# Pipelined transformer block: cross-attention, causal self-attention and gated four-expert feed-forward

A Trainium2 kernel in raw Bass, and a series of changes to it. Each change is traced through the code, then its result is given.

The kernel takes 64 sequences in 16 groups of four through four pipelined parts: `N` (first norm and queries/keys), `A` (cross-attention), `B` (self-attention) and `M` (experts). At step `t` these parts work on groups `t+1`, `t`, `t-1` and `t-2`; `RAMP` and `TAIL` are unrolled around the `Fori` loop. Every engine walks the same `SCHEDULE` and issues only its own share of each entry. The eight PSUM banks rotate through `RINGS`, ordered by the counting semaphores `filled` and `drained`. The Scalar engine writes full-precision queries or keys to `whole`, the Vector engine splits them into high and low parts, and the sync engine passes these through DRAM scratch into the stacked operands `qd` and `kst`, with a semaphore count for every handover.

## The inputs

The reference program's inputs, by name, type and shape:

~~~text
x: float32 [64, 128, 128]
ctx_768: float32 [64, 120, 96]
g_xattn: float32 [1]
g_ffn: float32 [1]
L0_xattn_Wq: float32 [128, 128]
L0_xattn_bq: float32 [128]
L0_xattn_Wk: float32 [96, 128]
L0_xattn_bk: float32 [128]
L0_xattn_Wv: float32 [96, 128]
L0_xattn_bv: float32 [128]
L0_xattn_Wo: float32 [128, 128]
L0_xattn_bo: float32 [128]
L0_ffn_n1_w: float32 [128]
L0_ffn_n2_w: float32 [128]
L0_ffn_wq: float32 [128, 128]
L0_ffn_wk: float32 [128, 128]
L0_ffn_wv: float32 [128, 128]
L0_ffn_wo: float32 [128, 128]
L0_ffn_qn_w: float32 [8]
L0_ffn_kn_w: float32 [8]
L0_ffn_gate_w: float32 [4, 128]
L0_ffn_e0_up: float32 [256, 128]
L0_ffn_e0_down: float32 [128, 256]
L0_ffn_e1_w1: float32 [256, 128]
L0_ffn_e1_w2: float32 [256, 128]
L0_ffn_e1_down: float32 [128, 256]
L0_ffn_e2_l1: float32 [256, 128]
L0_ffn_e2_l2: float32 [256, 256]
L0_ffn_e2_l3: float32 [256, 256]
L0_ffn_e2_l4: float32 [128, 256]
L0_ffn_e3_down: float32 [128, 128]
L0_ffn_e3_up: float32 [256, 128]
L0_ffn_e3_out: float32 [128, 256]
~~~

## The kernel

This version passes the check below. Parts that the changes do not touch are left out, as marked.

~~~python
from contextlib import ExitStack
import numpy as np
import concourse.bass as bass
from concourse import mybir
F32 = mybir.dt.float32
BF16 = mybir.dt.bfloat16
F32R = mybir.dt.float32r
ALU = mybir.AluOpType
ACT = mybir.ActivationFunctionType
AX = mybir.AxisListType
P = 128
SEQS = 64
KV = 120
DC = 96
H = 16
HD = 8
E = 4
HID = 256
KEEP = 32
UP = P - KEEP
G = 4
NG = SEQS // G
TOK = G * P
CT = G * KV
HT = 4
NT = H // HT
VW = HD + 1
SPLIT = 3
HIGH_LOW = {"q": (0, 1, 0), "k": (0, 0, 1)}
LN_EPS = 1e-5
RMS_EPS = 1.1920929e-07
SCALE = float(HD) ** -0.5
MASKED = -1e30
F32_MAX = float(np.finfo(np.float32).max)
WCOLS = [("Wq", P), ("Wk", P), ("Wv", P), ("Wo", P), ("wqk", 2 * P), ("wv", P), ("wo", UP), ("gate", P),
# ... lines 36 to 38 left out
VCOLS = ["bq", "bk", "n1", "n2", "qn", "kn", "gx", "gf"]
ROWS = ["bv", "bo"]
M_FILLS = [("e1_w1", 0), ("e1_w2", 0), ("e1_w1", 1), ("e1_w2", 1), ("e2_l1", 0), ("e2_l1", 1), ("e0_up", 0), ("e0_up", 1),
           ("down", 1), ("e2_l2", 0), ("e2_l2", 1), ("down", 0), ("e3_down", 0), ("e2_l3", 0), ("e2_l3", 1),
           ("e3_up", 0), ("e3_up", 1), ("down", 2), ("down", 3)]
HID_AT = {"e1": 0, "e2_l1": 2, "e0_up": 4, "e2_l2": 0, "e3_down": 4, "e2_l3": 2, "e3_up": 0}
DOWN_OF = {0: "e0_up", 1: "e1", 2: "e2_l3", 3: "e3_up"}
RINGS = {"s1": ["s1a", "s1b"], "s2": ["s2a", "s2b"], "x": ["xa", "xb"],
         "pvA": ["pv"], "pvB": ["pv", "s1a"], "tA": ["t"], "tB": ["t", "s1b"]}
BANKS = ["s1a", "s1b", "s2a", "s2b", "xa", "xb", "pv", "t"]
S1B_EARLY = 6
def first_scores():
    a, b = ([(p, "s1", (b, c), "s1") for b in range(G) for c in range(NT)] for p in "AB")
    fills = [("M", "fill", f, "x") for f in M_FILLS]
    between = {
        0: [("M", "squares", 0, None), ("B", "roots", 0, None)],
        1: [("B", "v", 0, "x"), ("M", "norm", 0, None)],
        2: [("B", "scale", 0, None), ("A", "v", 0, "x")],
        3: [("M", "copy", 0, None), ("B", "copy", 0, None), ("B", "qT", 0, "x"), ("B", "kT", 0, "x")],
        4: [("M", "xfT", 0, "x"), ("B", "norm", 0, None)],
        5: [("M", "logits", 0, "x"), fills.pop(0), ("A", "base", 0, None)],
        6: [fills.pop(0)],
        7: [fills.pop(0)],
        8: [fills.pop(0), ("M", "gates", 0, None)],
    }
    for i in range(9, len(a)):
# ... lines 65 to 69 left out
    for i, fill in enumerate(fills):
        s += [fill] + (b[i + S1B_EARLY - len(fills):i + S1B_EARLY - len(fills) + 1] if i >= len(fills) - S1B_EARLY else [])
    return s + [("M", "store", 0, None)]
def second_scores():
    tiles = [(p, b, c) for p in "AB" for b in range(G) for c in range(NT)]
    left = [("B", "s1", (b, c), "s1") for b in range(G) for c in range(NT)][S1B_EARLY:]
    later = {i: [tile] for i, tile in enumerate(left)}
    later[len(left)] = [("B", "mT", 0, "x")]
    later[2].append(("N", "load", 0, None))
    later[3].append(("N", "norm", 0, None))
    later[12] = [("N", "xT", 0, "x")]
    later[14] = [("N", "q", 0, "x")]
    later[16] = [("N", "k", 0, "x")]
    later[17] = [("N", "stacks", 0, None)]
    for i, (p, b, c) in enumerate(tiles):
        later.setdefault(i + 2, []).append((p, "pv", (b, c), "pv" + p if c == NT - 1 else None))
        if c == NT - 1:
            later.setdefault(i + 4, []).append((p, "oT", b, "t" + p))
            later.setdefault(i + 5, []).append((p, "nT", b, "x"))
            later.setdefault(i + 6, []).append((p, "wo", b, "x"))
    n = G * NT + 5
    later[n + 1].append(("A", "stats", 0, None))
    later[n + 4].append(("A", "norm", 0, None))
    later[n + 6].append(("A", "hT", 0, "x"))
    for b in range(G):
        later[n + 7 + b].append(("A", "qk", b, "x"))
    later[n + 10].append(("A", "squares", 0, None))
    s = []
    for i in range(len(tiles) + 6):
        if i < len(tiles):
            p, b, c = tiles[i]
            s.append((p, "s2", (b, c), "s2"))
        s += later.get(i, [])
    return s + [("B", "out", 0, None)]
def schedule_of_a_step():
    return first_scores() + second_scores()
SCHEDULE = schedule_of_a_step()
def bank_of_each_use():
    at, out = dict.fromkeys(RINGS, 0), {}
    for part, work, index, ring in SCHEDULE:
        if ring:
            out[part, work, index] = RINGS[ring][at[ring] % len(RINGS[ring])]
            at[ring] += 1
    return out
BANK = bank_of_each_use()
def uses_before(parts, key=None):
    n = dict.fromkeys(BANKS, 0)
    for part, work, index, ring in SCHEDULE:
        if (part, work, index) == key:
            break
        if ring and part in parts:
            n[BANK[part, work, index]] += 1
    return n
PARTS = "NABM"
RAMP = [(-1, "N"), (0, "NA"), (1, "NAB")]
LOOP = (2, NG - 1)
TAIL = [(NG - 1, "ABM"), (NG, "BM"), (NG + 1, "M")]
class Step:
# ... lines 128 to 144 left out
    def group(self, part):
        return self.t + 1 - PARTS.index(part)
    def first(self, part):
        return self.parts != PARTS and self.group(part) == 0
    def fills(self, *key):
        return self.base[BANK[key]] + self.before[key] + 1
    def drains(self, sources, fill=None):
        uses = {}
        for key in sources:
            uses[BANK[key]] = max(uses.get(BANK[key], 0), self.before[key] + 1)
        if fill is not None:
            uses[BANK[fill]] = max(uses.get(BANK[fill], 0), self.before[fill])
        pairs = [(bank, self.base[bank] + n) for bank, n in uses.items()]
        return [(bank, n) for bank, n in pairs if not isinstance(n, int) or n > 0]
def run_steps(engine, step):
    for t, parts in RAMP:
        step(Step(t, parts))
    with engine.Fori(*LOOP) as t:
        step(Step(t, PARTS))
    for t, parts in TAIL:
        step(Step(t, parts))
def build(nc, x, ctxT, weights, vcols, rows, out):
    ctx = ExitStack()
    with ctx:
        def sb(name, shape, dt=F32):
            return ctx.enter_context(nc.sbuf_tensor(name, shape, dt))
        def sem(name):
            return ctx.enter_context(nc.semaphore(name))
        psum = {b: ctx.enter_context(nc.psum_tensor(f"ps_{b}", [P, 512], F32)) for b in BANKS}
        filled = {b: sem(f"filled_{b}") for b in BANKS}
        drained = {b: sem(f"drained_{b}") for b in BANKS}
        W = sb("W", [P, sum(n for _, n in WCOLS)])
# ... lines 177 to 185 left out
        gx, gf = tg[:, 0:1], tg[:, 1:2]
        qns = sb("qns", [P, 1])
        bqs = sb("bqs", [P, 1])
        gxbo = sb("gxbo", [P, P])
        identf = sb("identf", [P, P])
        identb = sb("identb", [P, P], BF16)
        neg_half = sb("neg_half", [P, G])
        rms_eps = sb("rms_eps", [P, G])
        one = sb("one", [P, 1])
        lower = sb("lower", [P, E * E])
        above = sb("above", [P, 1, P], BF16)
        xt, xn, x1, xy, x2, ym = (sb(n, [P, G, P]) for n in ("xt", "xn", "x1", "xy", "x2", "ym"))
        hb = sb("hb", [P, G, P])
        ctT = sb("ctT", [DC, CT])
        xnT, xfT = (sb(n, [P, TOK]) for n in ("xnT", "xfT"))
        hT = sb("hT", [P, TOK])
        keys = {"A": KV, "B": P}
        whole = sb("whole", [P, TOK])
        xf = sb("xf", [P, G, P])
        split = {o: sb("split_" + o, [P, 2, TOK], F32R) for o in "qk"}
        scratch = {p + o: nc.dram_tensor(f"scratch_{p}{o}", [P * SPLIT, TOK], F32, kind="Internal").ap() for p in "AB" for o in "qk"}
        qTb = {p: sb("qTb" + p, [P, TOK], BF16) for p in "AB"}
        kTb = {p: sb("kTb" + p, [P, G * keys[p]], BF16) for p in "AB"}
        qd = {p: sb("qd" + p, [P, HT, NT, TOK], F32R) for p in "AB"}
        kst = {p: sb("kst" + p, [P, NT, G * keys[p]], F32R) for p in "AB"}
        kd = {p: sb("kd" + p, [P, H, G * keys[p]], BF16) for p in "AB"}
        V = {p: sb("V" + p, [P, G, H, VW]) for p in "AB"}
        mpad = {p: sb("mpad" + p, [P, P]) for p in "AB"}
        mneg = {p: mpad[p][:, 0:G * H].rearrange("p (j c b) -> p j c b", j=HT, c=NT) for p in "AB"}
        mTr = {p: sb("mT" + p, [G * H, P], F32R) for p in "AB"}
        qk = sb("qk", [P, G, 2 * P])
        rden = sb("rden", [P, H])
        on = sb("on", [P, P])
        onT = sb("onT", [P, P])
        hid = sb("hid", [P, 6, TOK])
        sq = sb("sq", [P, G, 2 * P])
        sqM = hid[:, 2].rearrange("p (b d) -> p b d", b=G)
# ... lines 223 to 234 left out
        cmp = sb("cmp", [P, 2, G, E, E])
        gates = sb("gates", [P, G, E])
        const_loaded = sem("const_loaded")
        setup_dve, setup_pool, setup_act = sem("setup_dve"), sem("setup_pool"), sem("setup_act")
        setup_pool_chain = sem("setup_pool_chain")
        x_loaded, ctx_loaded, stored = sem("x_loaded"), sem("ctx_loaded"), sem("stored")
        kd_loaded = {p: sem("kd_loaded" + p) for p in "AB"}
        stacks_loaded = {p: sem("stacks_loaded" + p) for p in "AB"}
        m_loaded = {p: sem("m_loaded" + p) for p in "AB"}
        cast_ready = {p: sem("cast_ready" + p) for p in "AB"}
        split_ready = {o: sem("split_ready_" + o) for o in "qk"}
        split_stored = {o: sem("split_stored_" + o) for o in "qk"}
        a_stats, a_rstd, xn_ready, x1_base = (sem(n) for n in ("a_stats", "a_rstd", "xn_ready", "x1_base"))
        x1_copied, b_stats, b_pow, b_rs, hb_ready = (sem(n) for n in ("x1_copied", "b_stats", "b_pow", "b_rs", "hb_ready"))
        x2_ready, sq_ready, hs_ready, root_ready, hr_ready, qk_ready = (sem(n) for n in ("x2_ready", "sq_ready", "hs_ready", "root_ready", "hr_ready", "qk_ready"))
        y_ready = sem("y_ready")
        m_sq, m_ms, m_r, xf_ready, y_copied = (sem(n) for n in ("m_sq", "m_ms", "m_r", "xf_ready", "y_copied"))
        gate_step, gate_exp, silu_tanh = (sem(n) for n in ("gate_step", "gate_exp", "silu_tanh"))
        rden_ready = {p: sem("rden_ready" + p) for p in "AB"}
        GROUP_KD, GROUP_STACKS, GROUP_M, USE_STORED = 16 * H, 16 * 2 * HT, 16 * HT, 16 * SPLIT
        def uses_of_split(st, part):
            g = st.group(part)
            if part == "N":
                return 0 if st.first("N") else 2 * g - 1
            return min(2 * g + 2, 2 * NG - 1) if isinstance(g, int) else 2 * g + 2
        SETUP_DVE, SETUP_POOL, SETUP_ACT = 1, 1, 1
        GATE_STEPS = 16
        block = ctx.enter_context(nc.Block())
        @block.sync
        def _(sp):
            sp.dma_start(W[:], weights).then_inc(const_loaded, 16)
            sp.dma_start(vc[:], vcols).then_inc(const_loaded, 16)
            sp.dma_start(rw[:], rows).then_inc(const_loaded, 16)
            def store_split(st, part, to, o):
                n, g = uses_of_split(st, part), st.group(part)
                if not st.first(part):
                    sp.wait_ge(stacks_loaded[to], g * GROUP_STACKS)
                sp.wait_ge(split_ready[o], n * 2 + 2)
                width = G * keys[to] if o == "k" else TOK
                rows3 = scratch[to + o].rearrange("(p s) t -> p s t", s=SPLIT)
                for s in range(SPLIT):
                    sp.dma_start(rows3[:, s, 0:width], split[o][:, HIGH_LOW[o][s], 0:width].bitcast(F32)).then_inc(split_stored[o], 16)
            def load_stacks(st, part, to):
                n = uses_of_split(st, part)
                sp.wait_ge(split_stored["q"], n * USE_STORED + USE_STORED)
                sp.wait_ge(split_stored["k"], n * USE_STORED + USE_STORED)
                rows = HD * SPLIT
                for j in range(HT):
                    at = slice(32 * j, 32 * j + rows)
                    q, k = (scratch[to + o].rearrange("(c j r) t -> j r c t", j=HT, r=rows)[j] for o in "qk")
                    sp.dma_start(qd[to][at, j, :, :].bitcast(F32), q).then_inc(stacks_loaded[to], 16)
                    sp.dma_start(kst[to][at, :, :].bitcast(F32), k[:, :, 0:G * keys[to]]).then_inc(stacks_loaded[to], 16)
            def load_block_diagonal_keys(st, part, to):
                sp.wait_ge(cast_ready[to], st.group(part) * 2 + 2)
                for h in range(H):
                    r = slice(h * HD, h * HD + HD)
                    sp.dma_start(kd[to][r, h, :], kTb[to][r, :]).then_inc(kd_loaded[to], 16)
            def step(st):
                for part, work, index in st.works:
                    g = st.group(part)
                    if (part, work) == ("N", "load"):
                        if not st.first("N"):
                            sp.wait_ge(xn_ready, g)
                            sp.wait_ge(x1_base, g)
# ... lines 299 to 312 left out
                        store_split(st, "B", "B", "k")
                        load_stacks(st, "B", "B")
                    elif work == "mT":
                        sp.wait_ge(drained[BANK[part, "mT", 0]], st.fills(part, "mT", 0))
                        for j in range(HT):
                            row = 32 * j + HD * SPLIT
                            sp.dma_start(qd[part][row:row + 1, j, :, :].rearrange("p c (b q) -> p (c b) q", b=G).bitcast(F32),
                                         mTr[part][j * NT * G:(j + 1) * NT * G, :].bitcast(F32)).then_inc(m_loaded[part], 16)
            sp.wait_ge(setup_pool, SETUP_POOL)
            sp.wait_ge(setup_dve, SETUP_DVE)
            run_steps(sp, step)
        @block.gpsimd
        def _(pool):
            chain = [0]
            def link(ins):
                chain[0] += 1
                ins.then_inc(setup_pool_chain, 1)
                pool.wait_ge(setup_pool_chain, chain[0])
            link(pool.memset(identf[:], 0.0))
            link(pool.affine_select(out=identf[:], in_=identf[:], compare_op=ALU.not_equal, fill=1.0, base=0,
                                    pattern=[[-1, P]], channel_multiplier=1))
            link(pool.tensor_copy(identb[:], identf[:]))
            link(pool.memset(above[:], 0.0))
            link(pool.affine_select(out=above[:], in_=above[:], compare_op=ALU.is_ge, fill=MASKED, base=0,
                                    pattern=[[0, 1], [-1, P]], channel_multiplier=1))
            link(pool.memset(neg_half[:], -0.5))
            link(pool.memset(rms_eps[:], RMS_EPS))
            link(pool.memset(one[:], 1.0))
            link(pool.memset(lower[:], 0.0))
            for e in range(E):
                if e:
                    link(pool.memset(lower[:, e * E:e * E + e], 1.0))
            pool.wait_ge(setup_act, SETUP_ACT)
            link(pool.tensor_tensor(gxbo[:], bo, gx.to_broadcast([P, P]), ALU.mult))
            pool.memset(V["A"][:, :, :, HD:VW], 1.0)
            link(pool.memset(V["B"][:, :, :, HD:VW], 1.0))
            pool.memset(rB[:], 0.0).then_inc(setup_pool, 1)
            pool.wait_ge(setup_pool, 1)
            ones = one[:].rearrange("p (a b) -> p a b", a=1).to_broadcast([P, G, P])
            def step(st):
                for part, work, index in st.works:
# ... lines 354 to 360 left out
                    elif (part, work) == ("M", "copy"):
                        if not st.first("M"):
                            pool.wait_ge(stored, g * 16)
                        pool.tensor_tensor(ym[:], xy[:], ones, ALU.mult).then_inc(y_copied, 1)
# ... lines 365 to 367 left out
                    elif (part, work) == ("B", "copy"):
                        pool.wait_ge(b_stats, g * 3 + 3)
                        if not st.first("B"):
                            pool.wait_ge(y_copied, g)
                        pool.tensor_tensor(xy[:], x1[:], ones, ALU.mult).then_inc(x1_copied, 1)
# ... lines 373 to 385 left out
                    elif (part, work) == ("A", "base"):
                        if not st.first("A"):
                            pool.wait_ge(x2_ready, g)
                            pool.wait_ge(x1_copied, g)
# ... lines 390 to 400 left out
            run_steps(pool, step)
            pool.wait_ge(stored, NG * 16)
        @block.scalar
        def _(act):
# ... lines 405 to 407 left out
            def queries_or_keys(st, part, to, o, **affine):
                key = (part, {"N": o, "B": o + "T"}[part], 0)
                width = G * keys[to] if o == "k" else TOK
                bank = psum[BANK[key]][:, 0:width]
                act.wait_ge(filled[BANK[key]], st.fills(*key))
                nc.scalar.activation((qTb if o == "q" else kTb)[to][:], bank, ACT.Identity, **affine).then_inc(cast_ready[to], 1)
                n = uses_of_split(st, part)
                if o == "k":
                    act.wait_ge(split_ready["q"], n * 2 + 2)
                elif not isinstance(n, int) or n > 0:
                    act.wait_ge(split_ready["k"], n * 2)
                nc.scalar.activation(whole[:, 0:width], bank, ACT.Identity, **affine).then_inc(drained[BANK[key]], 1)
            def step(st):
                for part, work, index in st.works:
# ... lines 422 to 426 left out
                        nc.scalar.activation(xnT[:], bank[:], ACT.Copy).then_inc(done, 1)
                    elif (part, work) == ("N", "q"):
                        queries_or_keys(st, "N", "A", "q", bias=bqs[:], scale=SCALE)
                    elif (part, work) == ("N", "k"):
                        queries_or_keys(st, "N", "A", "k", bias=col["bk"])
                    elif (part, work) == ("M", "xfT"):
                        act.wait_ge(full, st.fills(*key))
                        nc.scalar.activation(xfT[:], bank[:], ACT.Identity, scale=col["n2"]).then_inc(done, 1)
                    elif (part, work) == ("A", "hT"):
                        act.wait_ge(full, st.fills(*key))
                        nc.scalar.activation(hT[:], bank[:], ACT.Identity, scale=col["n1"]).then_inc(done, 1)
                    elif (part, work) == ("A", "qk"):
                        act.wait_ge(full, st.fills(*key))
                        nc.scalar.activation(qk[:, index, :], bank[:, 0:2 * P], ACT.Copy).then_inc(done, 1)
                    elif (part, work) == ("B", "v"):
                        act.wait_ge(full, st.fills(*key))
                        nc.scalar.activation(V["B"][:, :, :, 0:HD].rearrange("p b h d -> p (b h) d"),
                                             bank[:].rearrange("p (n d) -> p n d", d=HD), ACT.Copy).then_inc(done, 1)
                    elif (part, work) == ("B", "roots"):
                        act.wait_ge(hs_ready, g * 2 + 2)
                        nc.scalar.activation(hr[:], hs[:], ACT.Sqrt).then_inc(root_ready, 1)
                    elif (part, work) == ("B", "qT"):
                        queries_or_keys(st, "B", "B", "q", scale=qns[:])
                    elif (part, work) == ("B", "kT"):
                        queries_or_keys(st, "B", "B", "k", scale=col["kn"])
                    elif (part, work) == ("M", "gates"):
                        act.wait_ge(gate_step, g * GATE_STEPS + 3)
                        nc.scalar.activation(lg[:, 3], lg[:, 2], ACT.Exp).then_inc(gate_exp, 1)
                    elif work == "mT":
                        act.wait_ge(full, st.fills(*key))
                        nc.scalar.activation(mTr[part][:], bank[0:G * H, 0:P], ACT.Copy).then_inc(done, 1)
                    elif work == "fill" and index[0] == "e1_w1":
                        if index[1]:
                            for b, n in st.drains([("M", "fill", ("e1_w1", index[1] - 1))]):
                                act.wait_ge(drained[b], n)
                        act.wait_ge(full, st.fills(*key))
                        nc.scalar.activation(th, bank[:], ACT.Tanh, scale=0.5).then_inc(silu_tanh, 1)
                    elif work == "fill" and index[0] in HID_AT:
                        if index == ("e0_up", 0):
                            for b, n in st.drains([("M", "fill", ("e1_w1", 1)), ("M", "fill", ("e1_w2", 1))]):
                                act.wait_ge(drained[b], n)
                        act.wait_ge(full, st.fills(*key))
                        nc.scalar.activation(hid[:, HID_AT[index[0]] + index[1], :], bank[:], ACT.Gelu).then_inc(done, 1)
                    elif work == "s2":
# ... lines 471 to 481 left out
        def _(dve):
            def statistics(src, stats_of, mv, ve, stats, g):
                for b in range(G):
                    ins = nc.vector.bn_stats(stats_of[:, b, :], src[:, b, :])
                ins.then_inc(stats, 1)
                dve.wait_ge(stats, g * 3 + 1)
                nc.vector.memset(sm[:, 4, 3:4], 0.0)
                for b in range(G):
                    ins = nc.vector.bn_aggr(mv[:, b, :], stats_of[:, b, :])
                ins.then_inc(stats, 1)
                dve.wait_ge(stats, g * 3 + 2)
                nc.vector.tensor_scalar(ve[:], mv[:, :, 1], LN_EPS, None, ALU.add).then_inc(stats, 1)
            def split_rows(st, part, to, o):
                key = (part, {"N": o, "B": o + "T"}[part], 0)
                width = G * keys[to] if o == "k" else TOK
                n = uses_of_split(st, part)
                if not isinstance(n, int) or n > 0:
                    dve.wait_ge(split_stored[o], n * USE_STORED)
                dve.wait_ge(drained[BANK[key]], st.fills(*key))
                nc.vector.tensor_copy(split[o][:, 0, 0:width], whole[:, 0:width]).then_inc(split_ready[o], 1)
                dve.wait_ge(split_ready[o], n * 2 + 1)
                nc.vector.tensor_tensor(split[o][:, 1, 0:width], whole[:, 0:width], split[o][:, 0, 0:width].bitcast(F32),
                                        ALU.subtract).then_inc(split_ready[o], 1)
            def step(st):
                for part, work, index in st.works:
# ... lines 507 to 522 left out
                        dve.wait_ge(b_rs, g + 1)
                        for b in range(G):
                            ins = nc.vector.tensor_scalar(hb[:, b, :], x1[:, b, :], mvB[:, b, 0:1], rB[:, 5, b:b + 1],
                                                          ALU.subtract, ALU.mult)
                        ins.then_inc(hb_ready, 1)
                    elif (part, work) == ("B", "norm"):
                        if not st.first("B"):
                            dve.wait_ge(xf_ready, g)
                        for b in range(G):
                            ins = nc.vector.tensor_scalar(x2[:, b, :], x1[:, b, :], mvB[:, b, 0:1], rB[:, 0, b:b + 1],
                                                          ALU.subtract, ALU.mult)
                        ins.then_inc(x2_ready, 1)
                    elif (part, work) == ("M", "squares"):
                        dve.wait_ge(m_sq, g + 1)
                        nc.vector.tensor_reduce(ssM[:], sqM, AX.X, ALU.add).then_inc(m_ms, 1)
                        dve.wait_ge(m_ms, g * 2 + 1)
                        nc.vector.tensor_scalar(msM[:], ssM[:], 1.0 / P, RMS_EPS, ALU.mult, ALU.add).then_inc(m_ms, 1)
                    elif (part, work) == ("M", "norm"):
                        dve.wait_ge(m_r, g + 1)
                        for b in range(G):
                            ins = nc.vector.tensor_scalar(xf[:, b, :], x2[:, b, :], rM[:, b:b + 1], None, ALU.mult)
                        ins.then_inc(xf_ready, 1)
                    elif (part, work) in (("N", "q"), ("N", "k")):
                        split_rows(st, "N", "A", work)
                    elif (part, work) in (("B", "qT"), ("B", "kT")):
                        split_rows(st, "B", "B", work[0])
                    elif (part, work) == ("A", "v"):
                        dve.wait_ge(full, st.fills(*key))
                        for b in range(G):
                            ins = nc.vector.tensor_tensor(
                                V["A"][0:KV, b, :, 0:HD], bank[0:KV, b * P:(b + 1) * P].rearrange("p (h d) -> p h d", h=H),
                                bv[0:KV, :].rearrange("p (h d) -> p h d", h=H), ALU.add)
                        ins.then_inc(done, 1)
                    elif (part, work) == ("A", "squares"):
                        dve.wait_ge(sq_ready, g + 1)
                        nc.vector.tensor_reduce(hs[:], sq[:].rearrange("p b (h d) -> p (b h) d", d=HD), AX.X, ALU.add)\
                            .then_inc(hs_ready, 1)
                        dve.wait_ge(hs_ready, g * 2 + 1)
                        nc.vector.tensor_scalar(hs[:], hs[:], 1.0 / HD, RMS_EPS, ALU.mult, ALU.add).then_inc(hs_ready, 1)
                    elif (part, work) == ("B", "scale"):
                        dve.wait_ge(root_ready, g + 1)
                        nc.vector.reciprocal(hr[:], hr[:]).then_inc(hr_ready, 1)
# ... lines 565 to 569 left out
                    elif (part, work) == ("M", "logits"):
                        logits = bank[:].rearrange("p (b e) -> p b e", b=G)[:, :, 0:E]
                        dve.wait_ge(full, st.fills(*key))
                        nc.vector.tensor_scalar(lg[:, 0], logits, 0.0, F32_MAX, ALU.max, ALU.min)
                        nc.vector.tensor_scalar(lg[:, 1], logits, 0.0, -F32_MAX, ALU.min, ALU.max).then_inc(done, 1)
                    elif (part, work) == ("M", "gates"):
                        choose_experts(st, g)
                    elif work == "s1":
# ... lines 578 to 596 left out
                    elif work == "fill" and index[0] == "down":
# ... lines 598 to 600 left out
                        if n == 0:
                            dve.wait_ge(y_copied, g + 1)
                        else:
                            for b, v in st.drains([("M", "fill", order[n - 1])]):
                                dve.wait_ge(drained[b], v)
                        dve.wait_ge(full, st.fills(*key))
                        for b in range(G):
                            ins = nc.vector.scalar_tensor_tensor(
                                out=ym[:, b, KEEP:P], in0=bank[:, b * UP:(b + 1) * UP], scalar=gates[:, b, e:e + 1],
                                in1=ym[:, b, KEEP:P], op0=ALU.mult, op1=ALU.add)
                        ins.then_inc(done, 1)
# ... lines 612 to 635 left out
            def choose_experts(st, g):
                spot = BANK["M", "logits", 0]
                n = [0]
                def link(ins):
                    ins.then_inc(gate_step, 1)
                    n[0] += 1
                    dve.wait_ge(gate_step, g * GATE_STEPS + n[0])
                def over_experts(a):
                    return a.rearrange("p (b a) -> p b a", a=1).to_broadcast([P, G, E])
                dve.wait_ge(drained[spot], st.fills("M", "logits", 0))
                link(nc.vector.tensor_tensor(lg[:, 4], lg[:, 0], lg[:, 1], ALU.add))
# ... lines 647 to 663 left out
                link(nc.vector.tensor_reduce(lg[:, 6], cmp[:, 0], AX.X, ALU.add))
                link(nc.vector.tensor_scalar(lg[:, 7], lg[:, 6], 1.5, None, ALU.is_lt))
                link(nc.vector.tensor_tensor(lg[:, 6], lg[:, 5], lg[:, 7], ALU.mult))
                link(nc.vector.tensor_reduce(sm[:, 3], lg[:, 6], AX.X, ALU.add))
                link(nc.vector.tensor_scalar(sm[:, 1], sm[:, 3], 1e-8, None, ALU.add))
                link(nc.vector.reciprocal(sm[:, 2], sm[:, 1]))
                link(nc.vector.scalar_tensor_tensor(out=gates[:], in0=lg[:, 6], scalar=gf, in1=over_experts(sm[:, 2]),
                                                    op0=ALU.mult, op1=ALU.mult))
                assert n[0] == GATE_STEPS
            for p in "AB":
                nc.vector.memset(qd[p][:].bitcast(F32), 0.0)
                nc.vector.memset(kst[p][:].bitcast(F32), 1.0)
                nc.vector.memset(kd[p][:], 0.0)
                nc.vector.memset(mpad[p][:], 0.0)
            nc.vector.memset(psum["pv"][:], 0.0)
            dve.wait_ge(const_loaded, 48)
            dve.wait_ge(setup_act, SETUP_ACT)
            dve.wait_ge(setup_pool, SETUP_POOL)
            nc.vector.tensor_scalar(bqs[:], col["bq"], SCALE, None, ALU.mult)
            nc.vector.tensor_scalar(qns[:], col["qn"], SCALE, None, ALU.mult).then_inc(setup_dve, 1)
            dve.wait_ge(setup_dve, 1)
            run_steps(dve, step)
        @block.tensor
        def _(pe):
            pe.wait_ge(setup_dve, SETUP_DVE)
            mm = nc.tensor.matmul
            def transposes(st, key, of, n, sources=()):
                for b, v in st.drains(sources, key):
                    pe.wait_ge(drained[b], v)
                for b in range(n):
                    ins = nc.tensor.transpose(psum[BANK[key]][:, b * P:(b + 1) * P], of(b), identf[:])
                ins.then_inc(filled[BANK[key]], 1)
            def step(st):
                for part, work, index in st.works:
# ... lines 698 to 719 left out
                    elif (part, work) == ("M", "xfT"):
                        pe.wait_ge(xf_ready, g + 1)
                        transposes(st, key, lambda b: xf[:, b, :], G)
                    elif (part, work) == ("M", "logits"):
                        for b, v in st.drains([("M", "xfT", 0)], key):
# ... lines 725 to 741 left out
                    elif (part, work) in (("B", "qT"), ("B", "kT")):
                        pe.wait_ge(qk_ready, g + 1)
                        first = 0 if work == "qT" else P
                        transposes(st, key, lambda b: qk[:, b, first:first + P], G)
                    elif work == "s1":
# ... lines 747 to 753 left out
                        o = bank[:, 0:HT * k].rearrange("p (h k) -> p h k", h=HT)
                        ins = mm(o, qTb[part][:, b * P:(b + 1) * P], kd[part][:, c * HT:(c + 1) * HT, b * k:(b + 1) * k],
                                 start=True, stop=part == "A")
                        if part == "B":
# ... lines 758 to 763 left out
                    elif work == "s2":
# ... lines 765 to 771 left out
                        o = bank[0:k, :].rearrange("p (h q) -> p h q", h=HT)
                        ins = mm(o, kst[part][:, c, b * k:(b + 1) * k], qd[part][:, :, c, b * P:(b + 1) * P],
                                 start=True, stop=part == "A")
                        if part == "B":
# ... lines 776 to 794 left out
                    elif work == "wo":
                        for b, v in st.drains([(part, "nT", index)], key):
                            pe.wait_ge(drained[b], v)
                        n = P if part == "A" else UP
                        mm(bank[:, 0:n], onT[:], w["Wo"] if part == "A" else w["wo"], start=True, stop=True).then_inc(done, 1)
                    elif work == "fill" and index[0] == "down":
                        h = DOWN_OF[index[1]]
# ... lines 802 to 825 left out
def kernel(**inputs):
# ... lines 827 to 832 left out
    def wide(m):
        out = _np.zeros((P, m.shape[1]), m.dtype)
        out[:m.shape[0]] = m
        return out
    def chunks(m):
        return _np.concatenate([m[:P], m[P:]], axis=1)
# ... lines 839 to 845 left out
    cols = {"bq": a["bq"], "bk": a["bk"], "n1": f["n1_w"], "n2": f["n2_w"], "qn": _np.tile(f["qn_w"], H),
            "kn": _np.tile(f["kn_w"], H), "gx": _np.repeat(i["g_xattn"], P), "gf": _np.repeat(i["g_ffn"], P)}
# ... lines 848 to 855 left out
    args = [nc.dram_tensor(f"in_{n}", v.shape, mybir.dt.from_np(v.dtype), kind="ExternalInput").ap() for n, v in arrays.items()]
    o = nc.dram_tensor("out_x", (SEQS, P, P), F32, kind="ExternalOutput").ap()
# ... lines 858 to 861 left out
~~~

## The check

Each version is built for the chip and then run in the instruction-level simulator with its race detector on. The run must end, and the outputs must be finite and agree with the reference within bounds. A version can fail by a data race (a PSUM bank conflict among them), a semaphore race, a deadlock, NaN or inf, wrong values, a read of memory that it has not written, or a refusal by the build. The simulator fills memory that was never written with NaN and refuses most reads of bytes that still belong to an earlier tile.

## Change 1, to the kernel above

~~~diff
--- before.py
+++ after.py
@@ -201,7 +201,7 @@
         hT = sb("hT", [P, TOK])
         keys = {"A": KV, "B": P}
         whole = sb("whole", [P, TOK])
-        xf = sb("xf", [P, G, P])
+        xf = whole[:].rearrange("p (b d) -> p b d", b=G)
         split = {o: sb("split_" + o, [P, 2, TOK], F32R) for o in "qk"}
         scratch = {p + o: nc.dram_tensor(f"scratch_{p}{o}", [P * SPLIT, TOK], F32, kind="Internal").ap() for p in "AB" for o in "qk"}
         qTb = {p: sb("qTb" + p, [P, TOK], BF16) for p in "AB"}
~~~

The change drops the separate buffer `xf` and makes it a view of `whole`, reshaped to the same groups. Two things are to be checked: whether `("M", "norm")` writes `xf` only after `split_rows` has finished with the earlier contents of `whole`, and whether `queries_or_keys` writes `whole` only after the `("M", "xfT")` transposes have read `xf`.

The Vector engine both reads `whole` in `split_rows` and writes `xf` in `("M", "norm")`. Before a step's norm, the last such read is the subtraction of a key split (in `LOOP` that of `("N", "k")`), queued one step earlier. The queue is strict FIFO, as the Trainium skill states in "PSUM — Partial Sum Buffer", and `dve.wait_ge(m_ms, g * 2 + 1)` between them waits for a reduction queued behind that subtraction. This place holds.

In `SCHEDULE` the ring `x` serves `("B", "v")`, `("A", "v")`, `("B", "qT")`, `("B", "kT")`, `("M", "xfT")`, hence banks `xa`, `xb`, `xa`, `xb`, `xa`. The `xfT` transposes wait for two drains of `xa` in the step. The second is posted by the `whole` activation of `qT`, so queries already cover `xf` when the read starts.

The `kT` activation into `whole` waits for `filled["xb"]`, raised by transposes ahead of `xfT`, and for `split_ready["q"]` at `n * 2 + 2`, raised by the Vector engine's query split. Neither counts an `xfT` transpose. From `t = 2`, the first step with `M`, this write is unordered against that read.

Verdict: it fails with a data race.

Result: the version failed with a data race.

~~~text
RaceCondition: Single-core race (core 0)
WRITE(whole) without proper synchronization with prior op READ(whole) which is PE instruction #471, but this WRITE is only synchronized with PE instructions through #469.
Prior Instruction I-3669 :  PE Matmult wait:S[drained_xa]>=R[PE_tmp_3666] out=[dt.float32@ps_xa_set:[[512, 128], [1, 128]]] in=[dt.float32@identf_set:[[128, 128], [1, 128]], dt.float32@whole_set:[[512, 128], [1, 128]]] start_tensor_calc=True stop_tensor_calc=True is_transpose=True tile_size=(128, 128) tile_position=(0, 0) 
Current Instruction I-952 : ACT Activation wait:S[split_ready_q]>=R[Activation_tmp_949] out=[dt.float32@whole_set:[[512, 128], [1, 512]]] in=[dt.float32@ps_xb_set:[[512, 128], [1, 512]], 0, dt.float32@vc_set+5:[[8, 128], [1, 1]], 0] func=ActivationFunctionType.Identity  update:S[drained_xb]++1
~~~

## Change 2, to the kernel above

~~~diff
--- before.py
+++ after.py
@@ -254,6 +254,8 @@
         GROUP_KD, GROUP_STACKS, GROUP_M, USE_STORED = 16 * H, 16 * 2 * HT, 16 * HT, 16 * SPLIT
         def uses_of_split(st, part):
             g = st.group(part)
+            if part == "M":
+                return 2 * g + 4 if not isinstance(g, int) else 2 * NG if g == NG - 1 else min(2 * g + 4, 2 * NG - 1)
             if part == "N":
                 return 0 if st.first("N") else 2 * g - 1
             return min(2 * g + 2, 2 * NG - 1) if isinstance(g, int) else 2 * g + 2
@@ -538,6 +540,7 @@
                         dve.wait_ge(m_ms, g * 2 + 1)
                         nc.vector.tensor_scalar(msM[:], ssM[:], 1.0 / P, RMS_EPS, ALU.mult, ALU.add).then_inc(m_ms, 1)
                     elif (part, work) == ("M", "norm"):
+                        dve.wait_ge(split_ready["k"], uses_of_split(st, "M") * 2)
                         dve.wait_ge(m_r, g + 1)
                         for b in range(G):
                             ins = nc.vector.tensor_scalar(xf[:, b, :], x2[:, b, :], rM[:, b:b + 1], None, ALU.mult)
~~~

The change gives `uses_of_split` a case for part `"M"` and makes the Vector engine wait on `split_ready["k"]` before `("M", "norm")`. Two things are to be checked: whether in `LOOP` the awaited count is reached by `split_rows` calls placed ahead of that wait, and whether in `TAIL` the bounds with `NG` equal the uses of `split` made by then.

Each `split_rows` call for `k` raises `split_ready["k"]` by 2. In `LOOP`, `M` has `g = t - 2`, so `2 * g + 4` is `2t` uses and the wait asks for `4t`. Ahead of step `t`, `N` has run in steps -1 to `t-1`, which is `t+1` calls, and `B` in steps 1 to `t-1`, which is `t-1` calls: `2t` together. At `t = 2` that is 4 uses and a count of 8. All of them stand earlier on the Vector engine's own queue, and their own waits are passed before the new one is reached, so it closes no circle.

In `TAIL`, `N` has made 16 calls. At `t = 15`, `B` has made 14, and `min(30, 31)` gives 30. At `t = 16` it has made 15, and `min(32, 31)` gives 31. At `t = 17`, `g == NG - 1` selects `2 * NG = 32`, against 16 + 16 calls made.

The other callers pass `"N"` or `"B"` and keep their values, and `xf` keeps its own buffer, so the data flow is unchanged.

Verdict: it passes the check.

Result: the version passed the check.

## Change 3, on top of change 2

~~~diff
--- before.py
+++ after.py
@@ -201,7 +201,7 @@
         hT = sb("hT", [P, TOK])
         keys = {"A": KV, "B": P}
         whole = sb("whole", [P, TOK])
-        xf = sb("xf", [P, G, P])
+        xf = whole[:].rearrange("p (b d) -> p b d", b=G)
         split = {o: sb("split_" + o, [P, 2, TOK], F32R) for o in "qk"}
         scratch = {p + o: nc.dram_tensor(f"scratch_{p}{o}", [P * SPLIT, TOK], F32, kind="Internal").ap() for p in "AB" for o in "qk"}
         qTb = {p: sb("qTb" + p, [P, TOK], BF16) for p in "AB"}
~~~

The change replaces the buffer `xf` by a reshaped view of `whole`, in a kernel where `("M", "norm")` already waits on `split_ready["k"]`. Two things are to be checked: whether that wait covers every earlier `split_rows` read of `whole`, and whether the `("M", "xfT")` transposes finish reading `xf` before `queries_or_keys` for `("B", "qT")` writes `whole`.

In `LOOP` the norm waits for `uses_of_split(st, "M") * 2`, which with `g = t - 2` is `4t`. Before step `t`, `N` made `t+1` calls and `B` made `t-1`, each raising `split_ready["k"]` by 2, the second time from the subtraction that reads `whole`. Each key write of `whole` also waits for its query split at `n * 2 + 2`. The wait therefore covers every earlier read.

For `("B", "qT")`, `n` is `2 * g + 2 = 2t`, so its `whole` activation waits for `split_ready["k"]` at `4t`, the very count the norm awaited, and for `filled["xa"]`. Neither stands behind an `xfT` transpose of that step. Those transposes reuse `xa` after `qT`, and `st.drains(sources, key)` makes them wait for the drain that this activation posts. They read `xf` only after queries have replaced it.

Next, `("B", "kT")` writes the same 512 columns after `filled["xb"]`, raised by transposes ahead of `xfT`, and `split_ready["q"]`, raised by the query split. No wait orders that write against the `xfT` read, so the two race.

Verdict: it fails with a data race.

Result: the version failed with a data race.

~~~text
RaceCondition: Single-core race (core 0)
WRITE(whole) without proper synchronization with prior op READ(whole) which is PE instruction #471, but this WRITE is only synchronized with PE instructions through #469.
Prior Instruction I-3677 :  PE Matmult wait:S[drained_xa]>=R[PE_tmp_3674] out=[dt.float32@ps_xa_set:[[512, 128], [1, 128]]] in=[dt.float32@identf_set:[[128, 128], [1, 128]], dt.float32@whole_set:[[512, 128], [1, 128]]] start_tensor_calc=True stop_tensor_calc=True is_transpose=True tile_size=(128, 128) tile_position=(0, 0) 
Current Instruction I-952 : ACT Activation wait:S[split_ready_q]>=R[Activation_tmp_949] out=[dt.float32@whole_set:[[512, 128], [1, 512]]] in=[dt.float32@ps_xb_set:[[512, 128], [1, 512]], 0, dt.float32@vc_set+5:[[8, 128], [1, 1]], 0] func=ActivationFunctionType.Identity  update:S[drained_xb]++1
~~~
